# First full version of the fused two-layer group-norm and dynamic-conv kernel, in raw Bass with hand-placed semaphores

A Trainium2 kernel in raw Bass, reviewed for correctness before it was run.

## The reference

~~~python
import numpy as np
import jax
import jax.numpy as jnp
def _softmax(x, axis=-1):
    return jax.nn.softmax(x, axis=axis)
def _gelu(x):
    return jax.nn.gelu(x, approximate=True)
def _silu(x):
    return jax.nn.silu(x)
def _sigmoid(x):
    return jax.nn.sigmoid(x)
def _layernorm(x, axis=-1, eps=1e-5):
    m = jnp.mean(x, axis=axis, keepdims=True)
    v = jnp.var(x, axis=axis, keepdims=True)
    return (x - m) / jnp.sqrt(v + eps)
def _scatter_add(tgt, idx, src, axis=0):
    return tgt.at[idx].add(src)
def _segment_sum(src, seg, n):
    return jax.ops.segment_sum(src, seg, n)
kernel_name = 'mk_conv_preact_d2_conv_nhwc192_fe9032'
def setup_inputs(seed: int = 0):
    np.random.seed(seed)
    _w = jnp.asarray
    def _rec_inputs():
        import jax
        import jax.numpy as jnp
        _gk = jax.random.key(seed)
        x = -0.0003482 + 1 * jax.random.normal(jax.random.fold_in(_gk, 1), (4, 128, 192, 192), jnp.float32)
        return x
    x = _rec_inputs()
    def _L0_conv_setup():
        import jax, jax.numpy as jnp
        import numpy as np
        K_SIZE = 7
        key = jax.random.key(seed)
        k0, k1, k2, k3 = jax.random.split(key, 4)
        B, C, H, W = (4, 128, 192, 192)
        O, K = (128, K_SIZE)
        x = jax.random.normal(k0, (B, C, H, W), dtype=jnp.float32)
        offsets = jax.random.normal(k1, (B, K, H, W), dtype=jnp.float32) * 0.5
        tumor_center = jax.random.uniform(k2, (B, 2), dtype=jnp.float32) * H
        kernel_w = jax.random.normal(k3, (O * K, C), dtype=jnp.float32) / np.sqrt(C)
        kernel_b = jnp.zeros((O * K,), dtype=jnp.float32)
        return {'x': x, 'offsets': offsets, 'tumor_center': tumor_center, 'kernel_w': kernel_w, 'kernel_b': kernel_b}
    _L0_conv_all = _L0_conv_setup()
    _L0_conv_in = {k: v for k, v in _L0_conv_all.items() if k in ('offsets', 'tumor_center', 'kernel_w', 'kernel_b', )}
    del _L0_conv_all
    def _L1_conv_setup():
        import jax, jax.numpy as jnp
        import numpy as np
        K_SIZE = 7
        key = jax.random.key(seed)
        k0, k1, k2, k3 = jax.random.split(key, 4)
        B, C, H, W = (4, 128, 192, 192)
        O, K = (128, K_SIZE)
        x = jax.random.normal(k0, (B, C, H, W), dtype=jnp.float32)
        offsets = jax.random.normal(k1, (B, K, H, W), dtype=jnp.float32) * 0.5
        tumor_center = jax.random.uniform(k2, (B, 2), dtype=jnp.float32) * H
        kernel_w = jax.random.normal(k3, (O * K, C), dtype=jnp.float32) / np.sqrt(C)
        kernel_b = jnp.zeros((O * K,), dtype=jnp.float32)
        return {'x': x, 'offsets': offsets, 'tumor_center': tumor_center, 'kernel_w': kernel_w, 'kernel_b': kernel_b}
    _L1_conv_all = _L1_conv_setup()
    _L1_conv_in = {k: v for k, v in _L1_conv_all.items() if k in ('offsets', 'tumor_center', 'kernel_w', 'kernel_b', )}
    del _L1_conv_all
    return {
        "x": x,
        "L0_conv_offsets": _L0_conv_in["offsets"],
        "L0_conv_tumor_center": _L0_conv_in["tumor_center"],
        "L0_conv_kernel_w": _L0_conv_in["kernel_w"],
        "L0_conv_kernel_b": _L0_conv_in["kernel_b"],
        "L1_conv_offsets": _L1_conv_in["offsets"],
        "L1_conv_tumor_center": _L1_conv_in["tumor_center"],
        "L1_conv_kernel_w": _L1_conv_in["kernel_w"],
        "L1_conv_kernel_b": _L1_conv_in["kernel_b"],
    }
def reference(x, L0_conv_offsets, L0_conv_tumor_center, L0_conv_kernel_w, L0_conv_kernel_b, L1_conv_offsets, L1_conv_tumor_center, L1_conv_kernel_w, L1_conv_kernel_b):
    import jax
    import jax.numpy as jnp
    def _L0_conv_ref(x, offsets, tumor_center, kernel_w, kernel_b):
        import jax, jax.numpy as jnp
        import numpy as np
        K_SIZE = 7
        B, C, H, W = x.shape
        K = K_SIZE
        O = kernel_w.shape[0] // K
        pad = K // 2
        dt = x.dtype
        h_c = tumor_center[:, 0][:, None, None]
        w_c = tumor_center[:, 1][:, None, None]
        h_idx = jnp.arange(H, dtype=dt)[None, :, None]
        w_idx = jnp.arange(W, dtype=dt)[None, None, :]
        dh = h_idx - h_c
        dw = w_idx - w_c
        rnorm = jnp.sqrt(dh * dh + dw * dw + 1e-06)
        dir_h = dh / rnorm
        dir_w = dw / rnorm
        base = jnp.linspace(-pad, pad, K, dtype=dt).reshape(1, K, 1, 1)
        h_grid = base * dir_h[:, None] + offsets
        w_grid = base * dir_w[:, None] + offsets
        h_grid = h_grid / (H - 1) * 2
        w_grid = w_grid / (W - 1) * 2
        grid = jnp.stack([w_grid, h_grid], axis=-1)
        del grid
        kern = jnp.einsum('bchw,fc->bfhw', x, kernel_w) + kernel_b[None, :, None, None]
        kern = kern.reshape(B, O, K, H, W)
        out = jnp.einsum('bchw,bokhw->bohw', x, kern)
        return out
    def _L1_conv_ref(x, offsets, tumor_center, kernel_w, kernel_b):
        import jax, jax.numpy as jnp
        import numpy as np
        K_SIZE = 7
        B, C, H, W = x.shape
        K = K_SIZE
        O = kernel_w.shape[0] // K
        pad = K // 2
        dt = x.dtype
        h_c = tumor_center[:, 0][:, None, None]
        w_c = tumor_center[:, 1][:, None, None]
        h_idx = jnp.arange(H, dtype=dt)[None, :, None]
        w_idx = jnp.arange(W, dtype=dt)[None, None, :]
        dh = h_idx - h_c
        dw = w_idx - w_c
        rnorm = jnp.sqrt(dh * dh + dw * dw + 1e-06)
        dir_h = dh / rnorm
        dir_w = dw / rnorm
        base = jnp.linspace(-pad, pad, K, dtype=dt).reshape(1, K, 1, 1)
        h_grid = base * dir_h[:, None] + offsets
        w_grid = base * dir_w[:, None] + offsets
        h_grid = h_grid / (H - 1) * 2
        w_grid = w_grid / (W - 1) * 2
        grid = jnp.stack([w_grid, h_grid], axis=-1)
        del grid
        kern = jnp.einsum('bchw,fc->bfhw', x, kernel_w) + kernel_b[None, :, None, None]
        kern = kern.reshape(B, O, K, H, W)
        out = jnp.einsum('bchw,bokhw->bohw', x, kern)
        return out
    def _gn(v, G=32, eps=1e-5):
        B_, H_, W_, C_ = v.shape
        g = v.reshape(B_, H_, W_, G, C_ // G)
        m = jnp.mean(g, axis=(1, 2, 4), keepdims=True)
        s = jnp.var(g, axis=(1, 2, 4), keepdims=True)
        return ((g - m) / jnp.sqrt(s + eps)).reshape(v.shape)
    def _ln_c(v, eps=1e-6):
        m = jnp.mean(v, axis=-1, keepdims=True)
        s = jnp.var(v, axis=-1, keepdims=True)
        return (v - m) / jnp.sqrt(s + eps)
    def _ln_t(v, eps=1e-5):
        m = jnp.mean(v, axis=-1, keepdims=True)
        s = jnp.var(v, axis=-1, keepdims=True)
        return (v - m) / jnp.sqrt(s + eps)
    def _to_tokens(v):
        B_, H_, W_, C_ = v.shape
        return v.reshape(B_, H_ * W_, C_)
    def _from_tokens(t, like):
        return t.reshape(like.shape)
    x = x + _L0_conv_ref(_gn(x), L0_conv_offsets, L0_conv_tumor_center, L0_conv_kernel_w, L0_conv_kernel_b)
    x = x + _L1_conv_ref(_gn(x), L1_conv_offsets, L1_conv_tumor_center, L1_conv_kernel_w, L1_conv_kernel_b)
    return x
_drawn_inputs = setup_inputs
def setup_inputs(seed=0):
    import zlib
    import numpy as np
    out = dict(_drawn_inputs(seed))
    spreads = {'L0_conv_kernel_b': (0.0, 0.1), 'L1_conv_kernel_b': (0.0, 0.1)}
    factors = {}
    for name, (base, spread) in spreads.items():
        noise = np.random.default_rng([zlib.crc32(name.encode()), seed]).standard_normal(out[name].shape)
        drawn = base * np.exp(spread * noise) if base else spread * noise
        out[name] = jnp.asarray(drawn.astype(out[name].dtype))
    for name, factor in factors.items():
        out[name] = (out[name] * factor).astype(out[name].dtype)
    return out
~~~

## The kernel

A first version; none has passed the check yet.

The kernel collapses each layer to x + S·Z, where S is the normalised channel sum and Z is a 128×128 product with the tap-summed weights. Group mean and variance are folded in as per-group scale and bias. A five-slot ring of image quarters keeps a whole image resident while the next one streams in. Matmuls run on float32r high and low parts for near-fp32 accuracy. Statistics for the next octet or layer are computed between the main steps, and all five engines are ordered by counting semaphores.

~~~python
from contextlib import ExitStack
import concourse.bass as bass
from concourse import mybir
F32 = mybir.dt.float32
F32R = mybir.dt.float32r
BF16 = mybir.dt.bfloat16
ALU = mybir.AluOpType
ACT = mybir.ActivationFunctionType
AX = mybir.AxisListType
C = 128
TAPS = 7
GROUPS = 32
EPS = 1e-5
QUARTERS = 4
SLOTS = 5
OCTET = 8
LAYERS = 2
def build(nc, x, w0, b0, w1, b1, out):
    B, _, H, W = x.shape
    ROWS = H // QUARTERS
    GW = W // GROUPS
    PIX = ROWS * GW
    PW = 2 * GW
    COUNT = C * H * GW
    HALF = PIX // 2
    OCTETS = GROUPS // OCTET
    STEPS0 = OCTET
    STEPS1 = OCTET // 2
    STEPS = OCTETS * (STEPS0 + 2 * STEPS1)
    assert PIX <= 512 and (PIX % 2, H % QUARTERS, W % GROUPS) == (0, 0, 0)
    slots, frees, spare = [list(range(QUARTERS))], [], SLOTS - 1
    for b in range(B):
        now = slots[-1]
        upper = sorted((0, 1), key=lambda q: abs(now[q] - spare))
        third = now[upper[1]]
        lower = sorted((2, 3), key=lambda q: abs(now[q] - third))
        frees.append(upper + lower)
        slots.append([spare, now[upper[0]], third, now[lower[0]]])
        spare = now[lower[1]]
    def slot(b, q):
        return slots[b][q]
    class Step:
        def __init__(s, b, layer, half, octet, k):
            s.b, s.layer, s.octet, s.k = b, layer, octet, k
            if layer == 0:
                s.half, pair = k % 2, k // 2
                s.t = STEPS * b + STEPS0 * octet + k
            else:
                s.half, pair = half, k
                s.t = STEPS * b + OCTETS * STEPS0 + OCTETS * STEPS1 * half + STEPS1 * octet + k
            s.buf = k % 2
            s.group = OCTET * octet + 2 * pair
            s.pair = pair
            low, high = sorted((slot(b, 2 * s.half), slot(b, 2 * s.half + 1)))
            s.quarters = slice(low, high + 1, high - low)
    def steps(b, layer, half, octet):
        return [Step(b, layer, half, octet, k) for k in range(STEPS1 if layer else STEPS0)]
    ctx = ExitStack()
    with ctx:
        def sb(name, shape, dt=F32):
            return ctx.enter_context(nc.sbuf_tensor(name, shape, dt))
        def sem(name):
            return ctx.enter_context(nc.semaphore(name))
        ring = sb("ring", [C, SLOTS, ROWS, W])
        x_hi = sb("x_hi", [C, 2, 2, ROWS, PW], F32R)
        x_lo = sb("x_lo", [C, 2, 2, ROWS, PW], F32R)
        s_sb = sb("s_sb", [C, 2, 2, PIX])
        squares = sb("squares", [C, 2 * PIX], BF16)
        bn_first = sb("bn_first", [C, GROUPS, 6])
        bn_rest = sb("bn_rest", [C, OCTET, QUARTERS - 1, 6])
        mean_sq = sb("mean_sq", [C, OCTET, 2 * QUARTERS])
        sq_sum = sb("sq_sum", [C, OCTET, 2 * QUARTERS])
        parts = [sb(f"parts{l}", [C, 2, GROUPS]) for l in range(LAYERS)]
        y_sum = sb("y_sum", [C, 2, GROUPS])
        x2_sum = sb("x2_sum", [C, 2, GROUPS])
        mean = sb("mean", [C, LAYERS, OCTET])
        ex2 = sb("ex2", [C, LAYERS, OCTET])
        var = sb("var", [C, LAYERS, OCTET])
        std = sb("std", [C, LAYERS, OCTET])
        tmp = sb("tmp", [C, LAYERS, OCTET])
        point5 = sb("point5", [C, OCTET])
        inv_var = sb("inv_var", [C, LAYERS, GROUPS])
        s_bias = sb("s_bias", [C, LAYERS, GROUPS])
        beta = sb("beta", [C, LAYERS, GROUPS])
        wt_hi = sb("wt_hi", [C, LAYERS, C], F32R)
        wt_lo = sb("wt_lo", [C, LAYERS, C], F32R)
        ones = sb("ones", [C, C], F32R)
        w_row = sb("w_row", [C, LAYERS])
        b_sum = sb("b_sum", [C, LAYERS])
        b_in = sb("b_in", [C, LAYERS, TAPS])
        s_ps = ctx.enter_context(nc.psum_tensor("s_ps", [C, 2, 2, 512], F32))
        z_ps = ctx.enter_context(nc.psum_tensor("z_ps", [C, 2, 2, 512], F32))
        stat_ps = z_ps[:, 0, 0, PIX:PIX + 2 * OCTET]
        prep = ring[:, QUARTERS].rearrange("p h w -> p (h w)")
        w_in = prep[:, 0:LAYERS * TAPS * C].rearrange("p (l n) -> p l n", l=LAYERS)
        w_sum = prep[:, LAYERS * TAPS * C:LAYERS * (TAPS + 1) * C].rearrange("p (l n) -> p l n", l=LAYERS)
        ident = prep[:, LAYERS * (TAPS + 1) * C:LAYERS * (TAPS + 1) * C + C]
        loaded = [sem(f"loaded{q}") for q in range(QUARTERS)]
        stored = [sem(f"stored{q}") for q in range(QUARTERS)]
        w_loaded = sem("w_loaded")
        ident_ready = sem("ident_ready")
        ones_ready = sem("ones_ready")
        w_summed = sem("w_summed")
        w_turned = sem("w_turned")
        w_hi_ready = sem("w_hi_ready")
        w_ready = sem("w_ready")
        half_ready = sem("half_ready")
        hi_ready = sem("hi_ready")
        lo_ready = sem("lo_ready")
        sums_ready = sem("sums_ready")
        s_ready = sem("s_ready")
        prod_ready = sem("prod_ready")
        y_ready = sem("y_ready")
        added = sem("added")
        squared = sem("squared")
        bn_done = sem("bn_done")
        chain = [sem(f"chain{l}") for l in range(LAYERS)]
        parts_ready = [sem(f"parts_ready{l}") for l in range(LAYERS)]
        stat_ready = [sem(f"stat_ready{l}") for l in range(LAYERS)]
        stat_read = [sem(f"stat_read{l}") for l in range(LAYERS)]
        var_ready = [sem(f"var_ready{l}") for l in range(LAYERS)]
        std_ready = [sem(f"std_ready{l}") for l in range(LAYERS)]
        coef_ready = [sem(f"coef_ready{l}") for l in range(LAYERS)]
        beta_ready = [sem(f"beta_ready{l}") for l in range(LAYERS)]
        def wait(e, s, value):
            if not (isinstance(value, int) and value <= 0):
                e.wait_ge(s, value)
        def columns(st, width, a=0):
            return ring[:, st.quarters, :, bass.ds(GW * st.group + GW * a, width)]
        def octets_of(b, o):
            return OCTETS * b + o
        def finishes(layer, half, o):
            if layer == 0:
                return ([(1, -1, 4)] if o != 0 else []) + ([(0, 1, 6)] if o != OCTETS - 1 else [])
            return [(1, -1, 2)] if (half, o) == (0, 0) else []
        def sections(e, b, emit):
            before = steps(b - 1, 1, 1, OCTETS - 1)[-2:] if b else [None, None]
            for layer, half in ((0, 0), (1, 0), (1, 1)):
                emit(layer, half, 0, 0, before)
                last = OCTETS - 1 if layer == 0 else OCTETS
                with e.Fori(1, last) as octet:
                    emit(layer, half, None, octet, steps(b, layer, half, octet - 1)[-2:])
                if layer == 0:
                    emit(layer, half, last, last, steps(b, layer, half, last - 1)[-2:])
                before = steps(b, layer, half, OCTETS - 1)[-2:]
        block = ctx.enter_context(nc.Block())
        @block.sync
        def _(sp):
            def load(b, q):
                sp.dma_start(ring[:, slot(b, q)], x[b, :, ROWS * q:ROWS * (q + 1)]).then_inc(loaded[q], 16)
            def store(b, q):
                sp.dma_start(out[b, :, ROWS * q:ROWS * (q + 1)], ring[:, slot(b, q)]).then_inc(stored[q], 16)
            sp.dma_start(w_in[:, 0], w0.rearrange("(o k) c -> o (k c)", k=TAPS)).then_inc(w_loaded, 16)
            sp.dma_start(w_in[:, 1], w1.rearrange("(o k) c -> o (k c)", k=TAPS)).then_inc(w_loaded, 16)
            sp.dma_start(b_in[:, 0], b0.rearrange("(o k) -> o k", k=TAPS)).then_inc(w_loaded, 16)
            sp.dma_start(b_in[:, 1], b1.rearrange("(o k) -> o k", k=TAPS)).then_inc(w_loaded, 16)
            for q in range(QUARTERS):
                load(0, q)
            sp.wait_ge(w_ready, LAYERS)
            load(1, 0)
            for b in range(B):
                for half in range(2):
                    sp.wait_ge(added, 2 * (STEPS * b + OCTETS * STEPS0 + OCTETS * STEPS1 * (half + 1)))
                    for i in (2 * half, 2 * half + 1):
                        q = frees[b][i]
                        store(b, q)
                        n = b + 1 + (i + 1) // QUARTERS
                        if n < B:
                            sp.wait_ge(stored[q], 16 * (b + 1))
                            load(n, (i + 1) % QUARTERS)
            for q in range(QUARTERS):
                sp.wait_ge(stored[q], 16 * B)
        @block.scalar
        def _(act):
            for l in range(LAYERS):
                act.wait_ge(w_turned, l + 1)
                nc.scalar.activation(wt_hi[:, l], z_ps[:, l, 0, 0:C], ACT.Copy).then_inc(w_hi_ready, 1)
            def split_hi(st):
                if st.layer == 0:
                    if isinstance(st.octet, int) and st.octet == 0 and st.k < 2:
                        for q in (2 * st.half, 2 * st.half + 1):
                            act.wait_ge(loaded[q], 16 * (st.b + 1))
                else:
                    first = Step(st.b, 0, 0, st.octet, 2 * st.pair + st.half)
                    act.wait_ge(added, 2 * first.t + 2)
                wait(act, prod_ready, 2 * st.t - 2)
                nc.scalar.activation(x_hi[:, st.buf], columns(st, PW), ACT.Copy).then_inc(hi_ready, 1)
            def scale_sums(st):
                act.wait_ge(coef_ready[st.layer], octets_of(st.b, st.octet) + 1)
                for a in range(2):
                    act.wait_ge(sums_ready, 2 * st.t + a + 1)
                    wait(act, y_ready, 2 * st.t + a - 1)
                    g = bass.ds(st.group + a, 1)
                    nc.scalar.activation(s_sb[:, a], s_ps[:, a, :, 0:PIX], ACT.Identity,
                                         scale=inv_var[:, st.layer, g], bias=s_bias[:, st.layer, g]
                                         ).then_inc(s_ready, 1)
            def square(st):
                for a in range(2):
                    act.wait_ge(added, 2 * st.t + a + 1)
                    nc.scalar.activation(squares[:].rearrange("p (q h w) -> p q h w", q=2, h=ROWS), columns(st, GW, a),
                                         ACT.Square,
                                         accum_out=x2_sum[:, st.half, bass.ds(st.group + a, 1)]).then_inc(squared, 1)
            def section(layer, half, o, octet, before):
                b = image
                line = before + steps(b, layer, half, octet)
                for two, one, st in zip(line, line[1:], line[2:]):
                    split_hi(st)
                    if one is not None:
                        scale_sums(one)
                    if two is not None and two.layer == 0:
                        square(two)
            for image in range(B):
                sections(act, image, section)
            scale_sums(steps(B - 1, 1, 1, OCTETS - 1)[-1])
        @block.gpsimd
        def _(pool):
            nc.gpsimd.memset(ident, 0.0).then_inc(ident_ready, 1)
            pool.wait_ge(ident_ready, 1)
            nc.gpsimd.affine_select(out=ident, in_=ident, compare_op=ALU.not_equal, fill=1.0, base=0,
                                    pattern=[[-1, C]], channel_multiplier=1).then_inc(ident_ready, 1)
            nc.gpsimd.memset(point5[:], 0.5).then_inc(half_ready, 1)
            pool.wait_ge(half_ready, 1)
            def split_lo(st):
                pool.wait_ge(hi_ready, st.t + 1)
                wait(pool, prod_ready, 2 * st.t - 2)
                nc.gpsimd.tensor_tensor(x_lo[:, st.buf], columns(st, PW), x_hi[:, st.buf].bitcast(F32),
                                        ALU.subtract).then_inc(lo_ready, 1)
            def root(l, n):
                pool.wait_ge(var_ready[l], n + 1)
                nc.gpsimd.tensor_tensor(std[:, l], var[:, l], point5[:], ALU.pow).then_inc(std_ready[l], 1)
            def section(layer, half, o, octet, before):
                b = image
                for st in steps(b, layer, half, octet):
                    if (layer, o, st.k) == (0, 0, 1):
                        root(0, octets_of(b, 0))
                    for l, rel, k in finishes(layer, half, o):
                        if st.k == min(k + 1, 3 if layer else 7):
                            root(l, octets_of(b, octet + rel) if layer == 0 else octets_of(b, OCTETS - 1))
                    split_lo(st)
            for image in range(B):
                sections(pool, image, section)
        @block.tensor
        def _(pe):
            pe.wait_ge(w_summed, 1)
            pe.wait_ge(ident_ready, 2)
            for l in range(LAYERS):
                nc.tensor.transpose(z_ps[:, l, 0, 0:C], w_sum[:, l], ident).then_inc(w_turned, 1)
            pe.wait_ge(w_ready, LAYERS)
            pe.wait_ge(ones_ready, 1)
            def add_channels(l, octet, n):
                pe.wait_ge(parts_ready[l], n + 1)
                nc.tensor.matmul(stat_ps.rearrange("p (j g) -> p j g", j=2), ones[:].bitcast(F32),
                                 parts[l][:, :, bass.ds(OCTET * octet, OCTET)], start=True, stop=True
                                 ).then_inc(stat_ready[l], 1)
                pe.wait_ge(stat_read[l], n + 1)
            def sums(st):
                pe.wait_ge(lo_ready, st.t + 1)
                for a in range(2):
                    wait(pe, s_ready, 2 * st.t + a - 1)
                    for q in range(2):
                        for part, x_part in enumerate((x_hi, x_lo)):
                            mm = nc.tensor.matmul(s_ps[:, a, q, 0:PIX], ones[:],
                                                  x_part[:, st.buf, q, :, GW * a:GW * (a + 1)],
                                                  start=(part == 0), stop=(part == 1))
                    mm.then_inc(sums_ready, 1)
            def products(st):
                for a in range(2):
                    wait(pe, added, 2 * st.t + a - 1)
                    for n, (wt, x_part) in enumerate(((wt_hi, x_hi), (wt_hi, x_lo), (wt_lo, x_hi))):
                        for q in range(2):
                            mm = nc.tensor.matmul(z_ps[:, a, q, 0:PIX], wt[:, st.layer],
                                                  x_part[:, st.buf, q, :, GW * a:GW * (a + 1)],
                                                  start=(n == 0), stop=(n == 2))
                    mm.then_inc(prod_ready, 1)
            def section(layer, half, o, octet, before):
                b = image
                for st in steps(b, layer, half, octet):
                    sums(st)
                    if (layer, o, st.k) == (0, 0, 0):
                        wait(pe, added, 2 * st.t - 1)
                        add_channels(0, 0, octets_of(b, 0))
                    for l, rel, k in finishes(layer, half, o):
                        if st.k == k:
                            pe.wait_ge(added, 2 * st.t - 1)
                            of = octet + rel if layer == 0 else OCTETS - 1
                            add_channels(l, of, octets_of(b, of))
                    products(st)
            for image in range(B):
                sections(pe, image, section)
        @block.vector
        def _(dve):
            nc.vector.memset(ones[:].bitcast(F32), 1.0).then_inc(ones_ready, 1)
            dve.wait_ge(w_loaded, 64)
            for l in range(LAYERS):
                nc.vector.tensor_reduce(w_sum[:, l], w_in[:, l].rearrange("p (k c) -> p c k", k=TAPS), AX.X, ALU.add)
            nc.vector.tensor_reduce(b_sum[:], b_in[:], AX.X, ALU.add).then_inc(w_summed, 1)
            dve.wait_ge(w_summed, 1)
            nc.vector.tensor_reduce(w_row[:], w_sum[:], AX.X, ALU.add).then_inc(w_summed, 1)
            for l in range(LAYERS):
                dve.wait_ge(w_hi_ready, l + 1)
                nc.vector.tensor_tensor(wt_lo[:, l], z_ps[:, l, 0, 0:C], wt_hi[:, l].bitcast(F32),
                                        ALU.subtract).then_inc(w_ready, 1)
            dve.wait_ge(w_summed, 2)
            LINKS = (7, 5)
            class Chain:
                def __init__(s, l, n):
                    s.l, s.at = l, LINKS[l] * n
                def link(s, instruction):
                    s.at = s.at + 1
                    instruction.then_inc(chain[s.l], 1)
                    dve.wait_ge(chain[s.l], s.at)
            def bn_quarter0(b, octet, half_of):
                for g in range(half_of * OCTET // 2, (half_of + 1) * OCTET // 2):
                    nc.vector.bn_stats(bn_first[:, bass.ds(OCTET * octet + g, 1)].rearrange("p g s -> p (g s)"),
                                       ring[:, slot(b, 0), :, bass.ds(GW * (OCTET * octet + g), GW)])
            def bn_late(b, octet, q, g):
                return nc.vector.bn_stats(bn_rest[:, g, q - 1],
                                          ring[:, slot(b, q), :, bass.ds(GW * (OCTET * octet + g), GW)])
            def channel_sums0(b, octet):
                n = octets_of(b, octet)
                dve.wait_ge(bn_done, n + 1)
                c = Chain(0, n)
                first = bn_first[:, bass.ds(OCTET * octet, OCTET)].rearrange("p g (r s) -> p g r s", s=3)
                rest = bn_rest[:].rearrange("p g q (r s) -> p g (q r) s", s=3)
                means = ((first[:, :, :, 1], slice(0, 2)), (rest[:, :, :, 1], slice(2, 2 * QUARTERS)))
                for m, to in means:
                    last = nc.vector.tensor_tensor(mean_sq[:, :, to], m, m, ALU.mult)
                c.link(last)
                for m2, to in ((first[:, :, :, 2], slice(0, 2)), (rest[:, :, :, 2], slice(2, 2 * QUARTERS))):
                    last = nc.vector.scalar_tensor_tensor(out=sq_sum[:, :, to], in0=mean_sq[:, :, to], scalar=float(HALF),
                                                          in1=m2, op0=ALU.mult, op1=ALU.add)
                c.link(last)
                nc.vector.tensor_reduce(parts[0][:, 1, bass.ds(OCTET * octet, OCTET)], sq_sum[:], AX.X, ALU.add)
                nc.vector.tensor_reduce(mean[:, 0], first[:, :, :, 1], AX.X, ALU.add)
                c.link(nc.vector.tensor_reduce(tmp[:, 0], rest[:, :, :, 1], AX.X, ALU.add))
                nc.vector.tensor_tensor(parts[0][:, 0, bass.ds(OCTET * octet, OCTET)], mean[:, 0], tmp[:, 0],
                                        ALU.add).then_inc(parts_ready[0], 1)
            def channel_sums1(b, octet):
                n = octets_of(b, octet)
                of = bass.ds(OCTET * octet, OCTET)
                dve.wait_ge(parts_ready[0], n + 1)
                dve.wait_ge(y_ready, 2 * (STEPS * b + STEPS0 * (octet + 1)))
                dve.wait_ge(squared, 2 * STEPS0 * (n + 1))
                c = Chain(1, n)
                nc.vector.tensor_tensor(parts[1][:, 1, of], x2_sum[:, 0, of], x2_sum[:, 1, of], ALU.add)
                c.link(nc.vector.tensor_tensor(tmp[:, 1], y_sum[:, 0, of], y_sum[:, 1, of], ALU.add))
                nc.vector.scalar_tensor_tensor(out=parts[1][:, 0, of], in0=parts[0][:, 0, of], scalar=float(HALF),
                                               in1=tmp[:, 1], op0=ALU.mult, op1=ALU.add).then_inc(parts_ready[1], 1)
            def read_stats(l, n):
                dve.wait_ge(stat_ready[l], n + 1)
                nc.vector.tensor_scalar(mean[:, l], stat_ps[:, 0:OCTET], (HALF if l == 0 else 1) / COUNT, None, ALU.mult)
                nc.vector.tensor_scalar(ex2[:, l], stat_ps[:, OCTET:2 * OCTET], 1.0 / COUNT, None,
                                        ALU.mult).then_inc(stat_read[l], 1)
            def coefficients(l, octet, n):
                of = bass.ds(OCTET * octet, OCTET)
                dve.wait_ge(stat_read[l], n + 1)
                c = Chain(l, n)
                c.at = c.at + (3 if l == 0 else 1)
                c.link(nc.vector.tensor_tensor(tmp[:, l], mean[:, l], mean[:, l], ALU.mult))
                c.link(nc.vector.tensor_tensor(var[:, l], ex2[:, l], tmp[:, l], ALU.subtract))
                nc.vector.tensor_scalar(var[:, l], var[:, l], 0.0, EPS, ALU.max, ALU.add).then_inc(var_ready[l], 1)
                dve.wait_ge(var_ready[l], n + 1)
                c.link(nc.vector.reciprocal(inv_var[:, l, of], var[:, l]))
                nc.vector.scalar_tensor_tensor(out=s_bias[:, l, of], in0=mean[:, l], scalar=-float(C),
                                               in1=inv_var[:, l, of], op0=ALU.mult, op1=ALU.mult).then_inc(coef_ready[l], 1)
                nc.vector.tensor_scalar(tmp[:, l], mean[:, l], w_row[:, l:l + 1], None,
                                        ALU.mult).then_inc(chain[l], 1)
            def offsets(l, octet, n):
                of = bass.ds(OCTET * octet, OCTET)
                dve.wait_ge(std_ready[l], n + 1)
                dve.wait_ge(chain[l], LINKS[l] * (n + 1))
                nc.vector.scalar_tensor_tensor(out=beta[:, l, of], in0=std[:, l], scalar=b_sum[:, l:l + 1],
                                               in1=tmp[:, l], op0=ALU.mult, op1=ALU.subtract).then_inc(beta_ready[l], 1)
            def multiply(st, a):
                u = 2 * st.t + a
                dve.wait_ge(s_ready, u + 1)
                dve.wait_ge(prod_ready, u + 1)
                g = bass.ds(st.group + a, 1)
                nc.vector.scalar_tensor_tensor(out=z_ps[:, a, :, 0:PIX], in0=z_ps[:, a, :, 0:PIX],
                                               scalar=beta[:, st.layer, g], in1=s_sb[:, a], op0=ALU.add, op1=ALU.mult,
                                               accum_out=None if st.layer else y_sum[:, st.half, g]).then_inc(y_ready, 1)
            def add(st, a):
                dve.wait_ge(y_ready, 2 * st.t + a + 1)
                xs = columns(st, GW, a)
                nc.vector.tensor_tensor(xs, z_ps[:, a, :, 0:PIX].rearrange("p q (h w) -> p q h w", w=GW), xs,
                                        ALU.add).then_inc(added, 1)
            def section(layer, half, o, octet, before):
                b = image
                dve.wait_ge(beta_ready[layer], octets_of(b, octet) + 1)
                ends = [(l, k, octet + rel if layer == 0 else OCTETS - 1) for l, rel, k in finishes(layer, half, o)]
                for st in steps(b, layer, half, octet):
                    for l, k, of in ends:
                        if st.k == k - 1:
                            (channel_sums1 if l else channel_sums0)(b, of)
                    multiply(st, 0)
                    add(st, 0)
                    multiply(st, 1)
                    for l, k, of in ends:
                        if st.k == k - 1:
                            read_stats(l, octets_of(b, of))
                    add(st, 1)
                    for l, k, of in ends:
                        if st.k == k - 1:
                            coefficients(l, of, octets_of(b, of))
                        if st.k == min(k + 1, 3 if layer else 7):
                            offsets(l, of, octets_of(b, of))
                    if layer == 0 and o != OCTETS - 1 and st.k < 4:
                        for g in (2 * st.k, 2 * st.k + 1):
                            for q in range(1, QUARTERS):
                                last = bn_late(b, octet + 1, q, g)
                        if st.k == 3:
                            last.then_inc(bn_done, 1)
                    if (layer, half) == (1, 0) and st.k < 2 and b + 1 < B:
                        if st.k == 0:
                            dve.wait_ge(loaded[0], 16 * (b + 2))
                        bn_quarter0(b + 1, octet, st.k)
            for image in range(B):
                if image == 0:
                    dve.wait_ge(loaded[0], 16)
                    with dve.Fori(0, OCTETS) as octet:
                        for j in range(2):
                            bn_quarter0(0, octet, j)
                for q in range(1, QUARTERS):
                    dve.wait_ge(loaded[q], 16 * (image + 1))
                    for g in range(OCTET):
                        last = bn_late(image, 0, q, g)
                last.then_inc(bn_done, 1)
                channel_sums0(image, 0)
                read_stats(0, octets_of(image, 0))
                coefficients(0, 0, octets_of(image, 0))
                offsets(0, 0, octets_of(image, 0))
                sections(dve, image, section)
def kernel(x, L0_conv_offsets, L0_conv_tumor_center, L0_conv_kernel_w, L0_conv_kernel_b,
           L1_conv_offsets, L1_conv_tumor_center, L1_conv_kernel_w, L1_conv_kernel_b):
    import numpy as np
    import concourse.bacc as bacc
    from concourse.bass_utils import run_bass_kernel_spmd
    nc = bacc.Bacc("TRN2", target_bir_lowering=False, num_devices=1, dynamic_dma_scratch_size=4096)
    given = {"x": x, "w0": L0_conv_kernel_w, "b0": L0_conv_kernel_b, "w1": L1_conv_kernel_w, "b1": L1_conv_kernel_b}
    arrays = {n: np.ascontiguousarray(a) for n, a in given.items()}
    aps = [nc.dram_tensor(n, a.shape, mybir.dt.from_np(a.dtype), kind="ExternalInput").ap() for n, a in arrays.items()]
    out = nc.dram_tensor("out", arrays["x"].shape, mybir.dt.from_np(arrays["x"].dtype), kind="ExternalOutput").ap()
    build(nc, *aps, out)
    return run_bass_kernel_spmd(nc, [arrays], core_ids=[0]).results[0]["out"]
~~~

## The check

The check is the build for the chip, then a run in the instruction-level simulator with its race detector on. The run must end, and the outputs must be finite and agree with the reference within bounds. The ways it can end:

A. it passes
B. a data race: two accesses to the same memory (SBUF, PSUM or DRAM) that nothing orders, a PSUM bank conflict among them
C. a semaphore race: a wait that different increments can meet, or an increment or clear that is not ordered with a wait and can change what the wait sees
D. deadlock or hang: instructions wait on each other for ever, whether the build finds the cycle, the simulator stops, or the run times out
E. NaN or inf turns up in an output or on the way
F. wrong values: finite, but they differ from the reference by more than the check allows
G. a read of memory that was never written or still holds another tile's data, or an access out of bounds
H. the build refuses the kernel: no space, an operand or instruction that the hardware rules do not allow, or a check of the builder such as low-precision accumulation
I. the chip stops the program with an error

## The review, before the run

Numbers: ROWS=48, GW=6, PIX=288, HALF=144, COUNT=147456, and 64 steps per image.

**Algebra.** S = inv_var·Σx − C·mean·inv_var, and beta = std·b_sum − mean·w_row. Their product matches the reference. The mean scale HALF/COUNT fits eight bn_stats means of 144 elements on 128 partitions. The hi/lo split drops only lo·lo.

**Space.** SBUF is about 215 KB per partition, of which the ring is 184320 B. That fits 224 KiB less the 4 KiB scratch. PSUM is exactly eight banks.

**Ring slots.** They run [0,1,2,3], [4,1,0,2], [3,4,1,0], [2,3,4,1]. The largest pair distance is 3, so the step is 27648 elements, under the 16-bit limit. Each `load(n, (i + 1) % QUARTERS)` lands in the slot just stored.

**Main pipeline.**
- `x_hi`/`x_lo`: reuse waits for `prod_ready` ≥ 2t−2, which is the products of step t−2. Safe.
- `s_ps`: PE waits for `s_ready` ≥ 2t+a−1. Safe.
- `s_sb`: ACT waits for `y_ready` ≥ 2t+a−1. Safe.
- `z_ps`: PE waits for `added` ≥ 2t+a−1. Safe.
- `stat_ps` shares bank (0,0) with `z_ps`. PE waits for `added` ≥ 2t−1 before the statistics matmul and for `stat_read` before products. DVE is then on the a=1 banks, so neither a collision nor cleared bits do harm.

**Counts.**
- `chain`: 3+3+1=7 for layer 0 and 1+3+1=5 for layer 1, as `LINKS` says.
- `bn_done`: one in the preamble plus three sections, four per image.
- `squared`: 16 per octet, matching `2 * STEPS0 * (n + 1)`.

**Deadlock.** DVE step k−1 needs the statistics matmul of PE step k. That needs `sums(k)` and `scale_sums(k-1)`, and ACT issues the latter right after `split_hi(k)`. Nothing loops back to `products(k)`. At an image boundary, ACT waits for quarters 0 and 1 before the last `scale_sums`. Both quarters depend on nothing later than layer-1 half 0. Quarters 2 and 3 are awaited one step later. Closed.

**DVE read-after-write.** Chains, `var_ready`, `y_ready` and `beta_ready` are among the waits that cover these.

**Prep slot.** `load(1, 0)` overwrites `w_in`, `w_sum` and `ident` after `w_ready` ≥ 2. That orders the transposes, the ACT copy and `w_row` before it, so the data is safe.

**DMA semaphores, the least trusted place.**
- `w_loaded` takes four DMAs, but its only wait is for the full 64.
- `stored[q]` is awaited in order, or finally for the full 64.
- For `loaded[1..3]`, the next load follows `added` counts that come after every earlier wait.
- For `loaded[0]` from image 1 on, the bn_quarter0 wait and ACT's early wait both precede the next load.
- The start-up is different. SP issues `load(0, q)` for q = 0..3, then `sp.wait_ge(w_ready, LAYERS)`, then `load(1, 0)`.

The `w_ready` chain runs w_loaded → DVE sums → PE transpose → ACT → DVE. It contains no wait on `loaded[0]`. So `load(0, 0)` and `load(1, 0)` both add 16 to `loaded[0]` with nothing ordering their completions.

DVE's `dve.wait_ge(loaded[0], 16)` and ACT's first `act.wait_ge(loaded[q], 16 * (st.b + 1))` want the first 16. Either DMA's increments, or a mixture, can supply them.

The overlap is real. The weights are under 1 MB, while each quarter is 4.7 MB and takes more than 10 µs. `load(1, 0)` is therefore probably issued while `load(0, 0)` is still moving.

The Trainium skill's DMA: Bandwidth & Descriptors page says one queue gives no FIFO completion, and warns against two in-flight DMAs sharing a semaphore. The three intervening loads make an actual misread unlikely, but a detector that reasons about order should object. A wait on `loaded[0]` ≥ 16 before `load(1, 0)` would close it.

**Other doubts.** These are `ones` written through an F32 bitcast and then used as float32r, a 2-D matmul output against a 3-D moving operand, bn_stats on a [C,48,6] input, and `ALU.pow` on GpSimd. Each could be refused by the builder. If the detector treats one queue as in-order, the version may well pass.

Chances: A 0.26, B 0.06, C 0.45, D 0.04, E 0.01, F 0.04, G 0.02, H 0.11, I 0.01.

Forecast: C.

## The result

The version failed with a semaphore race.

~~~text
SemaphoreRace: Activation (I-119) waits for semaphore $100 loaded0 >= 16, which can be met by SP (I-56) (incremented it to 16) and also by SP (I-61) (incremented it to 32): on hardware the wait may pass after either.
~~~

## The repair

A later version passed the same check. Against the failing version:

~~~diff
--- before.py
+++ after.py
@@ -65,7 +65,7 @@
         x_hi = sb("x_hi", [C, 2, 2, ROWS, PW], F32R)
         x_lo = sb("x_lo", [C, 2, 2, ROWS, PW], F32R)
         s_sb = sb("s_sb", [C, 2, 2, PIX])
-        squares = sb("squares", [C, 2 * PIX], BF16)
+        squares = sb("squares", [C, 2, 2 * PIX], BF16)
         bn_first = sb("bn_first", [C, GROUPS, 6])
         bn_rest = sb("bn_rest", [C, OCTET, QUARTERS - 1, 6])
         mean_sq = sb("mean_sq", [C, OCTET, 2 * QUARTERS])
@@ -97,6 +97,7 @@
         ident = prep[:, LAYERS * (TAPS + 1) * C:LAYERS * (TAPS + 1) * C + C]
         loaded = [sem(f"loaded{q}") for q in range(QUARTERS)]
         stored = [sem(f"stored{q}") for q in range(QUARTERS)]
+        waited = sem("waited")
         w_loaded = sem("w_loaded")
         ident_ready = sem("ident_ready")
         ones_ready = sem("ones_ready")
@@ -156,7 +157,7 @@
             sp.dma_start(b_in[:, 1], b1.rearrange("(o k) -> o k", k=TAPS)).then_inc(w_loaded, 16)
             for q in range(QUARTERS):
                 load(0, q)
-            sp.wait_ge(w_ready, LAYERS)
+            sp.wait_ge(added, 4)
             load(1, 0)
             for b in range(B):
                 for half in range(2):
@@ -185,11 +186,12 @@
                     act.wait_ge(added, 2 * first.t + 2)
                 wait(act, prod_ready, 2 * st.t - 2)
                 nc.scalar.activation(x_hi[:, st.buf], columns(st, PW), ACT.Copy).then_inc(hi_ready, 1)
-            def scale_sums(st):
+            def scale_sums(st, in_loop=False):
                 act.wait_ge(coef_ready[st.layer], octets_of(st.b, st.octet) + 1)
                 for a in range(2):
                     act.wait_ge(sums_ready, 2 * st.t + a + 1)
                     wait(act, y_ready, 2 * st.t + a - 1)
+                    act.wait_ge(w_ready, LAYERS)
                     g = bass.ds(st.group + a, 1)
                     nc.scalar.activation(s_sb[:, a], s_ps[:, a, :, 0:PIX], ACT.Identity,
                                          scale=inv_var[:, st.layer, g], bias=s_bias[:, st.layer, g]
@@ -197,7 +199,9 @@
             def square(st):
                 for a in range(2):
                     act.wait_ge(added, 2 * st.t + a + 1)
-                    nc.scalar.activation(squares[:].rearrange("p (q h w) -> p q h w", q=2, h=ROWS), columns(st, GW, a),
+                    done = 2 * STEPS0 * octets_of(st.b, st.octet) + 2 * st.k + a
+                    wait(act, squared, done - 1)
+                    nc.scalar.activation(squares[:, a].rearrange("p (q h w) -> p q h w", q=2, h=ROWS), columns(st, GW, a),
                                          ACT.Square,
                                          accum_out=x2_sum[:, st.half, bass.ds(st.group + a, 1)]).then_inc(squared, 1)
             def section(layer, half, o, octet, before):
@@ -206,7 +210,7 @@
                 for two, one, st in zip(line, line[1:], line[2:]):
                     split_hi(st)
                     if one is not None:
-                        scale_sums(one)
+                        scale_sums(one, in_loop=o is None)
                     if two is not None and two.layer == 0:
                         square(two)
             for image in range(B):
~~~

## Which parts matter

Each of these was run through the same check:

- the repair without its part at lines 100 to 100 (from `w_loaded = sem("w_loaded")`) of the failing version: passed the check
- the repair without its part at lines 193 to 193 (from `g = bass.ds(st.group + a, 1)`) of the failing version: passed the check
- only the part of the repair at lines 68 to 68 (from `squares = sb("squares", [C, 2 * PIX], BF16)`) of the failing version: was refused by the build ("ValueError: Input dims and shape must have the same length. input_dims = [["p"], ["q", "h", "w"]], input_shape = [128, 2, 576] /   line 213, in _: sections(act, image, section) /   line 139, in sections: emit(layer, half, 0, 0, before)")
- only the part of the repair at lines 159 to 159 (from `sp.wait_ge(w_ready, LAYERS)`) of the failing version: failed with a data race ("RaceCondition: Single-core race (core 0) / WRITE(squares) without proper synchronization with prior op WRITE(squares) which is Activation instruction #10, but this WRITE is only synchronized with Activation instructions through #6. / Prior Instruction I-139 : ACT Activation wait:S[added]>=1 out=[dt.bfloat16@squares_set:[[576, 128], [1, 576]], dt.float32@x2_sum_set:[[64, 128], [1, 1]]] in=[dt.float32@ring_set:[[46080, 128], [192, 96], [1, 6]], 0, 1, 0] func=ActivationFunctionType.Square  update:S[squared]++1")
- the repair without its part at lines 68 to 68 (from `squares = sb("squares", [C, 2 * PIX], BF16)`) of the failing version: was refused by the build ("ValueError: Input dims and shape must have the same length. input_dims = [["p"], ["q", "h", "w"]], input_shape = [128] /   line 217, in _: sections(act, image, section) /   line 140, in sections: emit(layer, half, 0, 0, before)")
- the repair without its part at lines 200 to 209 (from `nc.scalar.activation(squares[:].rearrange("p (q h w) -> p q h w", q=2,`) of the failing version: was refused by the build ("ValueError: Input dims and shape must have the same length. input_dims = [["p"], ["q", "h", "w"]], input_shape = [128, 2, 576] /   line 215, in _: sections(act, image, section) /   line 140, in sections: emit(layer, half, 0, 0, before)")

## Why

**The fault.** The first two loads that add to `loaded[0]` are at fault: nothing orders the second after the first has landed, or after the first waits on that semaphore. SP runs `load(0, q)` for four quarters, then these two lines:

`sp.wait_ge(w_ready, LAYERS)`
`load(1, 0)`

In SP's order, `load(0, 0)` is the first increment of `loaded[0]` and takes it to 16. `load(1, 0)` is the second and takes it to 32. These are the I-56 and I-61 of the message.

`w_ready` reaches 2 through `w_loaded`, the DVE sums, the PE transposes, ACT's `wt_hi` copies and DVE's `wt_lo` subtractions. No link of that chain waits on `loaded[0]`.

In ACT's program the `wt_hi` copies come first, and `act.wait_ge(loaded[q], 16 * (st.b + 1))` comes later, in `split_hi` for image 0. SP may therefore issue `load(1, 0)` before ACT has passed its wait for 16. Either load can then supply the count, which is what the tool reports.

DVE's `dve.wait_ge(loaded[0], 16)` has the same exposure by reading, since DVE's own `w_ready` increments precede it. The tool named only the Activation wait.

**What removes it.** The replacement is `sp.wait_ge(added, 4)`. Each step adds 2 to `added`, so 4 means steps 0 and 1 are finished.
- The add of step 0 follows `multiply`, which waits on `s_ready`. That comes from `scale_sums` of step 0, which ACT runs after `split_hi` of step 0 and its wait on `loaded[0]`.
- DVE's own wait on `loaded[0]` precedes its first add in program order.

The second increment now follows both waits, so this is a cure.

The old purpose survives too. PE waits for `w_ready` before any product, so `added` ≥ 4 implies that the weights in the spare slot are no longer needed. By this reading a smaller count would also order `loaded[0]` (not run).

With only this part applied, the semaphore message is gone and a different failure appears. The repair with only this part removed was not run.

**A second fault behind it.** That run stops on a data race: two ACT writes of `squares`. Counting ACT's engine instructions:
- #1–2 are the `wt_hi` copies.
- #3–4 are `split_hi` of steps 0 and 1, and #5–6 are `scale_sums` of step 0.
- #7 is `split_hi` of step 2, and #8–9 are `scale_sums` of step 1.
- #10 and #11 are the two squares of step 0.

The square at #11 waits for `added` ≥ 2, which proves ACT's progress only through #6. Both squares write the whole of the one `squares` buffer.

The repair gives `squares` two halves indexed by `a` and adds `wait(act, squared, done - 1)`. Square number `done` then waits for square `done` − 2, the last user of its half. The declaration and the use must change together: either one without the other is refused by the build over the rearranged shape. No printed line reads `squares`.

**Unrelated lines.** The semaphore `waited` and the added `act.wait_ge(w_ready, LAYERS)` can each be left out and the check still passes. The `in_loop` argument is never read in the printed body.

**Not settled.** No run shows whether a wait by SP on `loaded[0]` ≥ 16 before `load(1, 0)` would satisfy the checker. The increment would then follow the first load, but still would not follow ACT's wait.

## On a chip

It could do harm: the Trainium skill's "DMA: Bandwidth & Descriptors" page says that two in-flight DMAs sharing a semaphore can let a wait pass before the earlier one has fully landed, and reports stale reads from that. Here ACT or DVE would read part of slot 0 before image 0 had arrived. Three 4.7 MB loads stand between the two DMAs, so one SDMA engine would have to run far ahead of another; no run above measures that on a chip.

## The review in hindsight

The forecast was right. The deciding step was tracing what `w_ready` depends on: "It contains no wait on `loaded[0]`", together with naming both loads and the wait for the first 16.

There is one real flaw. The review never examined `squares`. Its same-engine section was headed "DVE read-after-write" and did not ask about ACT overwriting its own scratch. Both squares of a step write the full buffer, and `squared` was awaited only by DVE in `channel_sums1`; that was visible in the code and was the next failure once SP's wait was changed. Data race got only 0.06.

Untested is the statement that a wait on `loaded[0]` ≥ 16 before `load(1, 0)` "would close it". That orders the two increments, so the first 16 could then come from the first load alone, but it does not order the second increment against ACT's wait, and no run shows whether the checker accepts it. The repair that passed waits on `added`, which proves that the consumers have gone past their waits.

## What to carry to other kernels

For every semaphore that more than one DMA increments, check that the next DMA is issued only after the earlier ones are known to have landed, or after every wait for the earlier value has been passed (increments that one compute engine makes in order, such as `w_turned` here, passed the check without that), and give the prologue its own check, since a prefetch there can skip the steady state's ordering. A count that the consumers produce after passing those waits, such as `added` here, gives that order; a count from an unrelated chain does not. Also list the scratch outputs that nobody reads: two writes of one buffer by the same engine (matmuls apart) still need an ordering wait, an explicit drain or separate buffers to pass the race detector. Expect a first failure to hide a second.
